# A change to a kernel

A Trainium2 kernel in raw Bass. Each change is traced through the code before it is run; then its result is given, and at the end why.

## The kernel

This version passes the check below. Parts that the changes do not touch are left out, as marked.

~~~python
from contextlib import ExitStack
import concourse.bass as bass
from concourse import mybir
F32 = mybir.dt.float32
F32R = mybir.dt.float32r
BF16 = mybir.dt.bfloat16
I32 = mybir.dt.int32
ALU = mybir.AluOpType
ACT = mybir.ActivationFunctionType
AX_X = mybir.AxisListType.X
ds = bass.ds
def cond_residual_layers(nc, x, subject, bias, adapter, w, W, A, Bm, scal, out):
    B, C, T = x.shape
    S = w.shape[0]
    K, R, _ = A.shape
    P = 128
    TC = T // P
    G = 4
    GR = G * R
    assert 2 * C == P and T % P == 0 and T * 4 == 2048 and GR <= 64 and K == S == 8
    PAIRS = B // 2
    MIXED = K // 2
    XR = 4
    OR = 4
    PR = 8
    L0_QUAD = 4
    HELD = 4
    W_SUBJECT, W_PLACE = 0, 2
    HEAD = 4
    BODY = 8
    BODIES = 6
    TAIL = HEAD + BODY * BODIES
    assert PAIRS == 64 and BODIES == K - 2 and TAIL % 4 == 0 and TAIL <= PAIRS - MIXED
    with ExitStack() as ctx:
        def sb(name, shape, dt=F32):
            return ctx.enter_context(nc.sbuf_tensor(name, shape, dt))
        def sem(name):
            return ctx.enter_context(nc.semaphore(name))
        m_hi = sb("m_hi", [P, K * TC * T], F32R)
        m_lo = sb("m_lo", [P, K * TC * T], F32R)
        b_parts = sb("b_parts", [P, T], F32R)
        a_f = sb("a_f", [GR, T])
        a_parts = sb("a_parts", [P, T], F32R)
        b_nat = sb("b_nat", [P, K, TC * R])
        b_dup = sb("b_dup", [P, TC, P // G, G])
        o_ring = sb("o_ring", [P, OR, T])
# ... lines 47 to 55 left out
        low = m_f
        ident = sb("ident", [P, P])
        before = sb("before", [P, P])
# ... lines 59 to 64 left out
        neg = sb("neg", [P, 2])
# ... lines 66 to 79 left out
        batch = sb("batch", [1, B], I32)
        table = sb("table", [1, PAIRS * 4], I32)
        order = sb("order", [1, K], I32)
        with nc.sbuf_tensor("wt", [P, TC, T], F32) as wt, nc.sbuf_tensor("x_ring", [P, XR, T], F32) as x_ring:
            pass
        last_parts = sb("last_parts", [P, MIXED, TC, 2, 2, C], F32R)
        ps = ctx.enter_context(nc.psum_tensor("ps", [P, 8, 512], F32))
        FIRST = 2
        def b_bank(i):
            return 6 if isinstance(i, int) and i == 0 else 4
        def b_turned_at(i):
            return ps[:, b_bank(i), :].rearrange("p (c n) -> p n c", c=TC)
        def l0_count(j, u):
            if isinstance(j, int) and j < L0_QUAD:
                return j + 1
            return j - u % L0_QUAD + (2, 4)[u % 2]
        def l0_out(u):
            cols = TC * C * (u // 2 % 2)
            return ps[:, 6 * (u % 2):6 * (u % 2) + 2, cols:cols + TC * C]
# ... lines 99 to 106 left out
        scal_ready = sem("scal_ready")
        consts = sem("consts")
        consts_b = sem("consts_b")
        zeroed = sem("zeroed")
# ... lines 111 to 126 left out
        b_dupped = sem("b_dupped")
        b_turned = sem("b_turned")
        b_rounded = sem("b_rounded")
        b_ready = sem("b_ready")
        warmed = sem("warmed")
        a_in = sem("a_in")
        a_rounded = sem("a_rounded")
        a_ready = sem("a_ready")
        m_summed = sem("m_summed")
        m_added = sem("m_added")
        m_hi_ready = sem("m_hi_ready")
        m_ready = sem("m_ready")
# ... lines 139 to 150 left out
        low_ready = sem("low_ready")
        rest_zeroed = sem("rest_zeroed")
# ... lines 153 to 155 left out
        odd_out = [sem(f"odd_out{i}") for i in range(OR)]
        def at_least(eng, s, v):
            if not isinstance(v, int) or v > 0:
                eng.wait_ge(s, v)
        def pairs(eng, step, head=HEAD):
            for j in range(head):
                step(j, j, None)
            with eng.Fori(0, BODIES) as n:
                for u in range(BODY):
                    step(n * BODY + (head + u), (head + u) % 8, n)
            for j in range(head + BODY * BODIES, PAIRS):
                step(j, j % 8, None)
        def tiles_of(j, u, n):
            if n is not None:
                return {6: [(n + 2, 0)], 7: [(n + 2, 1)], 0: [(n + 2, 2)], 1: [(n + 2, 3)]}.get(u, [])
            return {1: [(1, 0), (1, 1)], 2: [(1, 2), (1, 3)]}.get(j, [])
        def sums_of(j, u, n):
            if n is not None:
                return {7: [(n + 2, 0)], 0: [(n + 2, 1)], 1: [(n + 2, 2)], 2: [(n + 2, 3)]}.get(u, [])
            return {2: [(1, 0), (1, 1)], 3: [(1, 2), (1, 3)]}.get(j, [])
        def n_of_mixed(j):
            return j - (PAIRS - MIXED) if isinstance(j, int) and j >= PAIRS - MIXED else None
        def words(eng, regs, where, most):
            eng.load(regs, where)
            return [eng.snap(r, min_val=0, max_val=most) for r in regs]
        def load_half(eng, slot, half, b, landed):
            eng.dma_start(x_ring[C * half:C * half + C, slot, :], x[ds(b, 1)]
                          .rearrange("b c t -> (b c) t")).then_inc(landed, 16)
        def load_x(eng, slot, b, landed):
            for half in range(2):
                load_half(eng, slot, half, b[half], landed)
        def after(j, u, each):
            return j * (each // XR) + (each - each // XR * (u % XR))
        block = ctx.enter_context(nc.Block())
        @block.sync
        def _(sp):
            with nc.allow_non_contiguous_dma(reason="indices, one per partition"):
                sp.dma_start(ids_i[:, 0:1], adapter.rearrange("(b a) -> b a", a=1)).then_inc(ids_in, 16)
            sp.dma_start(w_nat[:, 0, :], W[0:P, :]).then_inc(w_in[0], 16)
            sp.dma_start(p_all[:], w.rearrange("s c d -> c s d")).then_inc(w0_in, 16)
            sp.dma_start(w_nat[:, 1, :], W[P:2 * P, :]).then_inc(w_in[1], 16)
            regs = [sp.alloc_register(f"sp_word{i}") for i in range(2 * L0_QUAD)]
            def load_a(i):
                k, = words(sp, regs[:1], order[0:1, ds(i, 1)], K - 1)
                at_least(sp, a_ready, i)
                sp.dma_start(a_f[:], A[ds(k, 1)].rearrange("k r t -> r k t").to_broadcast([R, G, T])).then_inc(a_in, 16)
            def load_quad(j):
                b = words(sp, regs, batch[0:1, ds(j * 2, 2 * L0_QUAD)], B - 1)
                first = isinstance(j, int) and j == XR
                for i in range(L0_QUAD - 1) if first else (0, 2, 1, 3):
                    sp.wait_ge(l0_done, i + 1 if first else j - XR + (1, 3, 2, 4)[i])
                    load_x(sp, i, b[2 * i:2 * i + 2], x_in)
            sp.wait_ge(order_ready, 1)
            load_a(0)
            sp.wait_ge(batches_ready, 1)
            b = words(sp, regs, batch[0:1, 0:2 * L0_QUAD], B - 1)
            for i in range(2):
                load_half(sp, i, 0, b[2 * i], x_first[i])
            for i in range(2, XR):
                load_x(sp, i, b[2 * i:2 * i + 2], x_first[i])
            load_a(1)
            load_quad(XR)
            def step(j, u, n):
                if n is not None and u == 0:
                    load_a(n + 2)
                if u % L0_QUAD == 2 and (not isinstance(j, int) or j + XR + 2 < PAIRS):
                    load_quad(j + XR + 2)
                b, = words(sp, regs[:1], batch[0:1, ds(j * 2, 1)], B - 1)
                sp.wait_ge(out_ready, j + 1)
                sp.dma_start(out[ds(b, 1)].rearrange("b c t -> (b c) t"),
                             o_ring[0:C, u % OR, :]).then_inc(even_out[u % OR], 16)
            pairs(sp, step, 0)
            for slot in range(OR):
                sp.wait_ge(even_out[slot], 16 * (PAIRS // OR))
                sp.wait_ge(odd_out[slot], 16 * (PAIRS // OR))
        @block.gpsimd
        def _(pool):
            nc.gpsimd.iota(iota_i[:], [[1, B]], base=0, channel_multiplier=0).then_inc(consts, 1)
            nc.gpsimd.iota(pid_i[:], [[0, 1]], base=0, channel_multiplier=1).then_inc(consts, 1)
            nc.gpsimd.memset(ones[:], 1.0).then_inc(consts, 1)
            nc.gpsimd.memset(ident[:], 0.0).then_inc(consts, 1)
            pool.wait_ge(consts, 4)
            nc.gpsimd.affine_select(out=before[:], in_=ones[:], compare_op=ALU.is_gt, fill=0.0, base=0,
                                    pattern=[[1, P]], channel_multiplier=-1).then_inc(consts, 1)
            nc.gpsimd.affine_select(out=ident[:], in_=ident[:], compare_op=ALU.not_equal, fill=1.0, base=0,
                                    pattern=[[-1, P]], channel_multiplier=1).then_inc(consts, 1)
            pool.wait_ge(bnat_in, 16)
            regs = [pool.alloc_register(f"pool_word{i}") for i in range(2)]
            def dup_b(i):
                k, = words(pool, regs[:1], order[0:1, ds(i, 1)], K - 1)
                if isinstance(i, int) and i == 0:
                    pool.wait_ge(zeroed, 1)
                    pool.wait_ge(scal_ready, 1)
                at_least(pool, b_turned, i)
                nc.gpsimd.tensor_tensor(b_dup[:, :, 0:R, :],
                                        b_nat[:, ds(k, 1), :].rearrange("p k (c r) -> p (k c) r", c=TC)
                                        .unsqueeze(3).to_broadcast([P, TC, R, G]),
                                        scal_all[:, ds(k, 1)].unsqueeze(2).unsqueeze(3).to_broadcast([P, TC, R, G]),
                                        ALU.mult).then_inc(b_dupped, 1)
            pool.wait_ge(order_ready, 1)
            dup_b(0)
            pool.wait_ge(b_dupped, 1)
            pool.wait_ge(others_ready, 2)
            def step(j, u, n):
                slot = u % PR
                at_least(pool, x1_ready, j - (PR - 1 if n is None else min(PR - 1, HEAD - 1 + (u - HEAD) % BODY)))
                s = words(pool, regs, table[0:1, ds(j * 4 + W_SUBJECT, 2)], S - 1)
                if n is None and j == 0:
                    pool.wait_ge(p_ready, 1)
                def place_p(half):
                    rows = slice(C * half, C * half + C)
                    nc.gpsimd.tensor_copy(p_pair[rows, slot, :], p_all[:, ds(s[half], 1), :]
                                          .rearrange("p s d -> p (s d)")).then_inc(pair_ready, 1)
                at_least(pool, pair_ready, j * 4)
                place_p(1)
                pool.wait_ge(pair_ready, j * 4 + 1)
                place_p(0)
                if isinstance(j, int) and j == 0:
                    pool.wait_ge(bias_in, 16)
                for half in range(2):
                    nc.gpsimd.tensor_copy(bias_pair[:, slot, C * half:C * half + C], bias_all[:, ds(s[half], 1), :]
                                          .rearrange("p s d -> p (s d)")).then_inc(pair_ready, 1)
                if n is None and j == HEAD - 1:
                    dup_b(1)
                    pool.wait_ge(b_dupped, 2)
                if n is not None and u == 7:
                    dup_b(n + 2)
                    pool.wait_ge(b_dupped, n + 3)
            pairs(pool, step)
        @block.vector
        def _(dve):
            steps = [0]
            def did(ins):
                steps[0] += 1
                ins.then_inc(dve_step, 1)
                return steps[0]
            def need(number):
                dve.wait_ge(dve_step, number)
            def tt(o, a, b, op):
                return did(nc.vector.tensor_tensor(o, a, b, op))
# ... lines 296 to 300 left out
            did(nc.vector.tensor_copy(vals[:, 0:1], pid_i[:]))
            nc.vector.memset(b_dup[:], 0.0).then_inc(zeroed, 1)
            bits = [did(nc.vector.tensor_scalar(bits_i[:, part:part + 1], pid_i[:], 2 - part, None, ALU.bitwise_and))
                    for part in range(2)]
            need(bits[1])
            for part in range(2):
                nc.vector.tensor_scalar(neg[:, part:part + 1], bits_i[:, part:part + 1], -0.5 - 0.5 * part, None,
                                        ALU.mult).then_inc(zeroed, 1)
            dve.wait_ge(consts, 6)
            nc.vector.tensor_copy(ones_b[:], ones[:]).then_inc(consts_b, 1)
            nc.vector.tensor_copy(before_b[:], before[:]).then_inc(consts_b, 1)
            nc.vector.tensor_copy(ident_b[:], ident[:]).then_inc(consts_b, 1)
            nc.vector.memset(a_parts[GR:P, :].bitcast(F32), 0.0).then_inc(zeroed, 1)
            dve.wait_ge(ids_in, 16)
            need(iota_done)
            nc.vector.tensor_scalar(onehot[:], iota[:, 0:K], ids_i[:, 0:1], None, ALU.is_equal).then_inc(oh_ready, 1)
# ... lines 317 to 338 left out
            nc.vector.scalar_tensor_tensor(out=firsts[:], in0=iota[:, 0:K], scalar=place_of,
                                           in1=was_first.to_broadcast([P, K]),
                                           op0=ALU.is_equal, op1=ALU.mult).then_inc(firsts_ready, 1)
            need(even_done)
            ahead_done = did(nc.vector.scalar_tensor_tensor(out=picked[:, 3], in0=key[:], scalar=own_key, in1=even[:],
# ... lines 344 to 365 left out
            dve.wait_ge(batches_tabled, 1)
            nc.vector.tensor_copy(batch[:], ps[0:1, 1, 0:B]).then_inc(batches_ready, 1)
            dve.wait_ge(others_tabled, 1)
            rows_of = table[:].rearrange("a (j e) -> a j e", e=4)
            nc.vector.tensor_copy(rows_of[:, :, W_SUBJECT:W_SUBJECT + 2], ps[0:1, 7, B:2 * B]
                                  .rearrange("a (j h) -> a j h", h=2)).then_inc(others_ready, 1)
            nc.vector.tensor_copy(rows_of[:, :, W_PLACE:W_PLACE + 2], ps[0:1, 7, 2 * B:3 * B]
                                  .rearrange("a (j h) -> a j h", h=2)).then_inc(others_ready, 1)
            def a_split(i):
                dve.wait_ge(a_rounded, i + 1)
                nc.vector.scalar_tensor_tensor(out=a_parts[0:GR, :], in0=a_parts[0:GR, :], scalar=neg[0:GR, 0:1], in1=a_f[:],
                                               op0=ALU.mult, op1=ALU.add).then_inc(a_ready, 1)
            def b_split(i):
                dve.wait_ge(b_rounded, i + 1)
                nc.vector.scalar_tensor_tensor(out=b_parts[:], in0=b_parts[:], scalar=neg[:, 1:2], in1=b_turned_at(i),
                                               op0=ALU.mult, op1=ALU.add).then_inc(b_ready, 1)
            def m_add(t, chunk):
                dve.wait_ge(m_summed, t + 1)
                dve.wait_ge(m_ready, t - 1)
                nc.vector.tensor_tensor(m_f[:, chunk % 2], ps[:, 4 + chunk % 2, :], wt[:, chunk, :],
                                        ALU.add).then_inc(m_added, 1)
            def m_split(t, chunk):
                dve.wait_ge(m_hi_ready, t + 1)
                cols = ds(t * T, T) if not isinstance(t, int) else slice(t * T, t * T + T)
                nc.vector.tensor_tensor(m_lo[:, cols], m_f[:, chunk % 2], m_hi[:, cols], ALU.subtract).then_inc(m_ready, 1)
            def m_split_first(chunk):
                dve.wait_ge(m_hi_ready, chunk + 1)
                cols = slice(chunk * T, chunk * T + T)
                nc.vector.tensor_tensor(m_lo[:, cols], ps[:, FIRST + chunk, :], m_hi[:, cols],
                                        ALU.subtract).then_inc(m_ready, 1)
            def x1_add(j, u):
                dve.wait_ge(l0_done, l0_count(j, u))
                at_least(dve, x1_lo_ready, j - 1)
                if n_of_mixed(j) is not None:
                    at_least(dve, last_lo_ready, n_of_mixed(j) - 1)
                nc.vector.tensor_tensor(x1[:, u % 2].rearrange("p c (h d) -> p c h d", h=2),
                                        l0_out(u).rearrange("p h (c d) -> p c h d", c=TC),
                                        bias_pair[:, u % PR, :].rearrange("p (h d) -> p h d", h=2).unsqueeze(1)
                                        .to_broadcast([P, TC, 2, C]), ALU.add).then_inc(x1_ready, 1)
            def x1_split(j, u):
                dve.wait_ge(x1_hi_ready, j + 1)
                nc.vector.tensor_tensor(x1_lo[:, u % HELD], x1[:, u % 2], x1_hi[:, u % HELD],
                                        ALU.subtract).then_inc(x1_lo_ready, 1)
                if n_of_mixed(j) is not None:
                    dve.wait_ge(last_hi_ready, n_of_mixed(j) + 1)
                    parts = last_parts[:, n_of_mixed(j)]
                    nc.vector.tensor_tensor(parts[:, :, :, 1], x1[:, u % 2].rearrange("p c (h d) -> p c h d", h=2),
                                            parts[:, :, :, 0], ALU.subtract).then_inc(last_lo_ready, 1)
            def sum_out(j, u):
                i = n_of_mixed(j)
                dve.wait_ge(even_out[u % OR], after(j - OR, u, 16))
                dve.wait_ge(odd_out[u % OR], after(j - OR, u, 16))
                dve.wait_ge(l1_done, j + 1)
                dve.wait_ge(low_ready, 2 * i + 1)
                nc.vector.tensor_tensor(o_ring[0:C, u % OR, :], ps[0:C, 2 + u % 2, :], low[0:C, 0],
                                        ALU.add).then_inc(out_ready, 1)
                dve.wait_ge(l1_odd_done[i], 1)
                dve.wait_ge(rest_zeroed, 1)
                dve.wait_ge(low_ready, 2 * i + 2)
                nc.vector.tensor_tensor(o_ring[C:2 * C, u % OR, :], ps[0:C, 4 + u % 2, :], low[0:C, 1],
                                        ALU.add).then_inc(out_odd_ready, 1)
            dve.wait_ge(zeroed, 4)
            dve.wait_ge(w0_in, 16)
            nc.vector.tensor_tensor(p_all[:], p_all[:], ident[0:C, 0:C].unsqueeze(1).to_broadcast([C, S, C]),
                                    ALU.add).then_inc(p_ready, 1)
            dve.wait_ge(b_turned, 1)
            nc.vector.tensor_copy(b_parts[:], b_turned_at(0)).then_inc(b_rounded, 1)
            b_split(0)
            dve.wait_ge(wt_turned, 1)
            nc.vector.tensor_copy(wt[:, 0, :], ps[:, FIRST, :]).then_inc(wt_copied_too, 1)
            a_split(0)
            x1_add(0, 0)
# ... lines 438 to 450 left out
            def step(j, u, n):
                early = isinstance(j, int) and j < 2
                if n is None and j == TAIL:
                    nc.vector.memset(ps[0:C, 4:6, :], 0.0).then_inc(rest_zeroed, 1)
                for place_at, chunk in sums_of(j, u, n):
                    m_add(place_at * TC + chunk, chunk)
                for ahead in {1: (), 2: (2, 3)}.get(u % L0_QUAD, (3,)):
                    if not early and (not isinstance(j, int) or j + ahead < PAIRS):
                        x1_add(j + ahead, u + ahead)
                if not early and (not isinstance(j, int) or j + 2 < PAIRS):
                    x1_split(j + 2, u + 2)
                for place_at, chunk in sums_of(j, u, n):
                    m_split(place_at * TC + chunk, chunk)
                if n is not None and u == HEAD + 1:
                    a_split(n + 2)
                    b_split(n + 2)
                if n_of_mixed(j) is not None:
                    sum_out(j, u)
            pairs(dve, step)
        @block.scalar
        def _(act):
# ... lines 472 to 477 left out
            act.dma_start(bias_all[:], bias.rearrange("s d -> (s d)").rearrange("(a n) -> a n", a=1)
                          .to_broadcast([P, S * C]).rearrange("p (s d) -> p s d", s=S)).then_inc(bias_in, 16)
            regs = [act.alloc_register(f"act_word{i}") for i in range(4)]
            last_places = [[act.alloc_register(f"act_place{i}_{half}") for half in range(2)] for i in range(MIXED)]
            last_odd = [act.alloc_register(f"act_odd{i}") for i in range(MIXED)]
            last_batches = []
            act.wait_ge(consts, 3)
            nc.scalar.activation(x1[:, 0, 0, 0:1], ones[:, 0:1], ACT.Copy).then_inc(warmed, 1)
            def a_round(i):
                act.wait_ge(a_in, 16 + i * 16)
                at_least(act, m_summed, i * TC)
                nc.scalar.activation(a_parts[0:GR, :], a_f[:], ACT.Copy).then_inc(a_rounded, 1)
            def b_round(i):
                act.wait_ge(b_turned, i + 1)
                at_least(act, m_summed, i * TC)
                nc.scalar.activation(b_parts[:], b_turned_at(i), ACT.Copy).then_inc(b_rounded, 1)
            def m_round_first(chunk):
                act.wait_ge(m_summed, chunk + 1)
                nc.scalar.activation(m_hi[:, chunk * T:chunk * T + T], ps[:, FIRST + chunk, :],
                                     ACT.Copy).then_inc(m_hi_ready, 1)
            def m_round(t, chunk):
                act.wait_ge(m_added, t - TC + 1)
                cols = ds(t * T, T) if not isinstance(t, int) else slice(t * T, t * T + T)
                nc.scalar.activation(m_hi[:, cols], m_f[:, chunk % 2], ACT.Copy).then_inc(m_hi_ready, 1)
            def x1_round(j, u):
                act.wait_ge(x1_ready, j + 1)
                at_least(act, l1_done, j - HELD + 1)
                nc.scalar.activation(x1_hi[:, u % HELD], x1[:, u % 2], ACT.Copy).then_inc(x1_hi_ready, 1)
                if n_of_mixed(j) is not None:
                    act.wait_ge(m_added, (K - 1) * TC)
                    act.wait_ge(l0_done, PAIRS)
                    nc.scalar.activation(last_parts[:, n_of_mixed(j), :, :, 0], x1[:, u % 2].rearrange("p c (h d) -> p c h d", h=2),
                                         ACT.Copy).then_inc(last_hi_ready, 1)
            def copy_out(j, u):
                at_least(act, even_out[u % OR], after(j - OR, u, 16))
                at_least(act, odd_out[u % OR], after(j - OR, u, 16))
                act.wait_ge(l1_done, j + 1)
                nc.scalar.activation(o_ring[:, u % OR, :], ps[:, 2 + u % 2, :], ACT.Copy).then_inc(out_ready, 1)
            def copy_low(j, u):
                i = n_of_mixed(j)
                at_least(act, out_odd_ready, i)
                with act.If_ne(last_places[i][0], last_places[i][1]):
                    for half in range(2):
                        act.wait_ge(low_done[half][i], 1)
                        nc.scalar.activation(low[0:C, half], ps[C:2 * C, 2 + 2 * half + u % 2, :],
                                             ACT.Copy).then_inc(low_ready, 1)
                with act.Else():
                    nc.scalar.activation(low[0:C, 0], a_parts[C:2 * C, :].bitcast(F32), ACT.Copy).then_inc(low_ready, 1)
                    act.wait_ge(l1_done, j + 1)
                    nc.scalar.activation(low[0:C, 1], ps[C:2 * C, 2 + u % 2, :], ACT.Copy).then_inc(low_ready, 1)
            def store_odd(j, u, b):
                if n_of_mixed(j) is None:
                    act.wait_ge(out_ready, j + 1)
                else:
                    act.wait_ge(out_odd_ready, n_of_mixed(j) + 1)
                act.dma_start(out[ds(b, 1)].rearrange("b c t -> (b c) t"),
                              o_ring[C:2 * C, u % OR, :]).then_inc(odd_out[u % OR], 16)
            def copy_wt(c):
                act.wait_ge(wt_turned, c + 1)
                nc.scalar.activation(wt[:, c, :], ps[:, FIRST + c, :], ACT.Copy).then_inc(wt_copied, 1)
            act.wait_ge(order_summed, 1)
            nc.scalar.activation(order[:], ps[0:1, 7, 0:K], ACT.Copy).then_inc(order_ready, 1)
            act.wait_ge(scal_spread, 1)
            nc.scalar.activation(scal_all[:], ps[:, 6, 0:K], ACT.Copy).then_inc(scal_ready, 1)
            act.wait_ge(batches_ready, 1)
            b = words(act, regs, batch[0:1, 0:4], B - 1)
# ... lines 544 to 546 left out
            copy_wt(1)
            copy_wt(2)
            copy_wt(3)
            m_round_first(0)
            act.wait_ge(warmed, 1)
            x1_round(0, 0)
            m_round_first(1)
# ... lines 554 to 562 left out
            def step(j, u, n):
                sums_first = u % L0_QUAD == 2
                if sums_first:
                    for place_at, chunk in sums_of(j, u, n):
                        m_round(place_at * TC + chunk, chunk)
                if not isinstance(j, int) or 2 <= j < PAIRS - 2:
                    x1_round(j + 2, u + 2)
                if not sums_first:
                    for place_at, chunk in sums_of(j, u, n):
                        m_round(place_at * TC + chunk, chunk)
                if n is not None and u == HEAD:
                    a_round(n + 2)
                    b_round(n + 2)
                if n_of_mixed(j) is None:
                    b, = words(act, regs[:1], batch[0:1, ds(j * 2 + 1, 1)], B - 1)
                    copy_out(j, u)
                    store_odd(j, u, b)
                else:
                    copy_low(j, u)
                    store_odd(j, u, last_batches[n_of_mixed(j)])
                if isinstance(j, int) and PAIRS - 2 * MIXED <= j < PAIRS - MIXED:
                    i = j - (PAIRS - 2 * MIXED)
                    words(act, last_places[i], table[0:1, ds((j + MIXED) * 4 + W_PLACE, 2)], K - 1)
                    last_batches.extend(words(act, last_odd[i:i + 1], batch[0:1, ds((j + MIXED) * 2 + 1, 1)], B - 1))
            pairs(act, step)
        @block.tensor
        def _(pe):
# ... lines 590 to 592 left out
            nc.tensor.matmul(ps[:, 0, 0:K], ones_b[:], onehot[:], start=True, stop=True)
            nc.tensor.matmul(ps[:, 0, K:2 * K], before_b[:], onehot[:], start=True, stop=True).then_inc(counted, 1)
            def turn_w(o, c):
                nc.tensor.matmul(ps[:, FIRST + c, o * P:o * P + P], w_nat[:, o, c * P:c * P + P], ident[:],
                                 is_transpose=True, start=o == 0, stop=False)
            def turn_b(i):
                pe.wait_ge(b_dupped, i + 1)
                if not isinstance(i, int):
                    pe.wait_ge(m_added, i * TC - 1 - TC)
                elif i == 0:
                    pe.wait_ge(scal_ready, 1)
                else:
                    pe.wait_ge(m_ready, TC)
                for c in range(TC):
                    mm = nc.tensor.transpose(ps[:, b_bank(i), c * P:c * P + P],
                                             b_dup[:, c].rearrange("p r g -> p (r g)"), ident[:])
                mm.then_inc(b_turned, 1)
            pe.wait_ge(firsts_ready, 1)
            nc.tensor.matmul(ps[0:1, 7, 0:K], vals[:, 3:4], firsts[:], start=True, stop=True).then_inc(order_summed, 1)
            pe.wait_ge(scal_in, 16)
            nc.tensor.matmul(ps[:, 6, 0:K], ones[0:1, :], scal_row[:], start=True, stop=True).then_inc(scal_spread, 1)
            pe.wait_ge(place_ready, 1)
            nc.tensor.matmul(ps[0:1, 1, 0:B], vals[:, 0:1], place[:], start=True, stop=True).then_inc(batches_tabled, 1)
            pe.wait_ge(order_ready, 1)
            pe.wait_ge(vals_ready, 2)
# ... lines 618 to 632 left out
            def m_product_first(chunk):
                if chunk == 0:
                    pe.wait_ge(wt_copied_too, 1)
                else:
                    pe.wait_ge(wt_copied, chunk)
                nc.tensor.matmul(ps[:, FIRST + chunk, :], a_parts[:, chunk * P:chunk * P + P], b_parts[:],
                                 start=False, stop=True, skip_group_check=True).then_inc(m_summed, 1)
            def m_product(t, chunk):
                at_least(pe, m_added, t - TC - 1)
                nc.tensor.matmul(ps[:, 4 + chunk % 2, :], a_parts[:, chunk * P:chunk * P + P], b_parts[:],
                                 start=True, stop=True).then_inc(m_summed, 1)
            def first_inputs(j):
                pe.wait_ge(x_first[j], 32)
                pe.wait_ge(pair_ready, j * 4 + 4)
                at_least(pe, x1_ready, j - 1)
            def quad_inputs(j):
                pe.wait_ge(x_in, j * 32)
                pe.wait_ge(pair_ready, j * 4 + 4 * L0_QUAD)
                pe.wait_ge(x1_ready, j)
            def layer0(j, u):
                slot = u % XR
                x1_t = l0_out(u)
                for c in range(TC):
                    for side in range(2):
                        for half in range(2):
                            rows = slice(C * half, C * half + C)
                            at = c * P + side * C
                            mm = nc.tensor.matmul(x1_t[side * C:side * C + C, half, c * C:c * C + C],
                                                  x_ring[rows, slot, at:at + C], p_pair[rows, u % PR, :],
                                                  start=True, stop=True)
                mm.then_inc(l0_done, 1)
            def l0_at(j, u):
                if u % L0_QUAD == 2 and (not isinstance(j, int) or j + 2 < PAIRS):
                    return (2, 4, 3, 5)
                return ()
            def layer1_inputs(j):
                pe.wait_ge(x1_lo_ready, j + 1)
                at_least(pe, out_ready, j - 1)
                if n_of_mixed(j) is not None:
                    pe.wait_ge(last_lo_ready, n_of_mixed(j) + 1)
                    at_least(pe, out_odd_ready, n_of_mixed(j) - 1)
            def m_tile(m, k, c):
                return m[:, ds(k * (TC * T) + c * T, T)]
# ... lines 676 to 688 left out
            def layer1_apart(j, u, k):
                i = n_of_mixed(j)
                parts = last_parts[:, i]
                for half in range(2):
# ... lines 693 to 697 left out
                    for c in range(TC):
                        mm = nc.tensor.matmul(ps[0:C, bank, :], parts[:, c, half, 0], m_tile(m_lo, k[half], c),
                                              start=False, stop=c == TC - 1, skip_group_check=True)
                    mm.then_inc((l1_done, l1_odd_done[i])[half], 1)
            regs = [pe.alloc_register(f"pe_word{i}") for i in range(2)]
            pe.wait_ge(others_ready, 2)
            first_slot, = words(pe, regs[:1], table[0:1, W_PLACE:W_PLACE + 1], K - 1)
            first_inputs(0)
            layer0(0, 0)
            pe.wait_ge(a_ready, 1)
            pe.wait_ge(b_ready, 1)
            for c in range(TC):
                m_product_first(c)
# ... lines 711 to 713 left out
            def step(j, u, n):
                mixed = n_of_mixed(j) is not None
                l0_pairs = l0_at(j, u)
                if l0_pairs:
                    quad_inputs(j + 2)
                if n is None and j == 0:
                    k = [first_slot]
                else:
                    k = words(pe, regs[:2 if mixed else 1], table[0:1, ds(j * 4 + W_PLACE, 2 if mixed else 1)], K - 1)
                for i in l0_pairs:
                    layer0(j + i, u + i)
                if n is not None and u == HEAD:
                    turn_b(n + 2)
                if n is not None and u == HEAD + 2:
                    pe.wait_ge(m_ready, n * TC + 2 * TC)
                if n is None and j == TAIL + 1:
                    pe.wait_ge(m_ready, K * TC)
                    pe.wait_ge(rest_zeroed, 1)
                layer1_inputs(j)
                if mixed:
                    with pe.If_ne(regs[0], regs[1]):
                        layer1_apart(j, u, k)
                    with pe.Else():
                        layer1(j, u, k[0])
                else:
                    layer1(j, u, k[0], tiles_awaited=n is None and j == 0)
                if n is None and j == 0:
                    turn_b(1)
                for place_at, chunk in tiles_of(j, u, n):
                    pe.wait_ge(a_ready, place_at + 1)
                    pe.wait_ge(b_ready, place_at + 1)
                    m_product(place_at * TC + chunk, chunk)
            pairs(pe, step)
_INS = ['x', 'itok_B_0_7', 'fside_8xS_0', 'itok_B_0_6', 'L0_cond_weights', 'L1_cond_W', 'L1_cond_A', 'L1_cond_Bm',
        'L1_cond_scalings']
_OUTS = [((128, 64, 512), 'float32')]
def kernel(**inputs):
# ... lines 751 to 756 left out
    for name in _INS:
        a = _np.ascontiguousarray(inputs[name])
        arrays[f"in_{name}_dram"] = a
        args.append(nc.dram_tensor(f"in_{name}_dram", a.shape, _mybir.dt.from_np(a.dtype), kind="ExternalInput").ap())
    for i, (shape, dtype) in enumerate(_OUTS):
        dt = _mybir.dt.from_np(_np.dtype(dtype))
        args.append(nc.dram_tensor(f"out_{i}_dram", shape, dt, kind="ExternalOutput").ap())
# ... lines 764 to 767 left out
~~~

## The check

Each version is built for the chip and then run in the instruction-level simulator with its race detector on. The run must end, and the outputs must be finite and agree with the reference within bounds. A version can fail by a data race, a semaphore race, a deadlock, NaN or inf, wrong values, a read of memory that it has not written, or a refusal by the build. The simulator fills memory that was never written with NaN and refuses most reads of bytes that still belong to an earlier tile.

## Change 1, to the kernel above

~~~diff
--- before.py
+++ after.py
@@ -27,10 +27,10 @@
     HELD = 4
     W_SUBJECT, W_PLACE = 0, 2
     HEAD = 4
-    BODY = 8
-    BODIES = 6
+    BODY = 16
+    BODIES = 3
     TAIL = HEAD + BODY * BODIES
-    assert PAIRS == 64 and BODIES == K - 2 and TAIL % 4 == 0 and TAIL <= PAIRS - MIXED
+    assert PAIRS == 64 and 2 * BODIES == K - 2 and TAIL % 4 == 0 and TAIL <= PAIRS - MIXED
     with ExitStack() as ctx:
         def sb(name, shape, dt=F32):
             return ctx.enter_context(nc.sbuf_tensor(name, shape, dt))
@@ -39,8 +39,8 @@
         m_hi = sb("m_hi", [P, K * TC * T], F32R)
         m_lo = sb("m_lo", [P, K * TC * T], F32R)
         b_parts = sb("b_parts", [P, T], F32R)
-        a_f = sb("a_f", [GR, T])
-        a_parts = sb("a_parts", [P, T], F32R)
+        a_f = sb("a_f", [P, T])
+        a_parts = sb("a_parts", [P, 2, T], F32R)
         b_nat = sb("b_nat", [P, K, TC * R])
         b_dup = sb("b_dup", [P, TC, P // G, G])
         o_ring = sb("o_ring", [P, OR, T])
@@ -162,17 +162,21 @@
                 step(j, j, None)
             with eng.Fori(0, BODIES) as n:
                 for u in range(BODY):
-                    step(n * BODY + (head + u), (head + u) % 8, n)
+                    step(n * BODY + (head + u), (head + u) % BODY, n)
             for j in range(head + BODY * BODIES, PAIRS):
                 step(j, j % 8, None)
         def tiles_of(j, u, n):
             if n is not None:
-                return {6: [(n + 2, 0)], 7: [(n + 2, 1)], 0: [(n + 2, 2)], 1: [(n + 2, 3)]}.get(u, [])
+                return {6: [(n * 2 + 2, 0)], 7: [(n * 2 + 2, 1)], 8: [(n * 2 + 2, 2)], 9: [(n * 2 + 2, 3)],
+                        14: [(n * 2 + 3, 0)], 15: [(n * 2 + 3, 1)], 0: [(n * 2 + 3, 2)], 1: [(n * 2 + 3, 3)]}.get(u, [])
             return {1: [(1, 0), (1, 1)], 2: [(1, 2), (1, 3)]}.get(j, [])
         def sums_of(j, u, n):
             if n is not None:
-                return {7: [(n + 2, 0)], 0: [(n + 2, 1)], 1: [(n + 2, 2)], 2: [(n + 2, 3)]}.get(u, [])
+                return {7: [(n * 2 + 2, 0)], 8: [(n * 2 + 2, 1)], 9: [(n * 2 + 2, 2)], 10: [(n * 2 + 2, 3)],
+                        15: [(n * 2 + 3, 0)], 0: [(n * 2 + 3, 1)], 1: [(n * 2 + 3, 2)], 2: [(n * 2 + 3, 3)]}.get(u, [])
             return {2: [(1, 0), (1, 1)], 3: [(1, 2), (1, 3)]}.get(j, [])
+        def half_of(u, n):
+            return 0 if n is None or HEAD + 2 <= u < HEAD + 6 else 1
         def n_of_mixed(j):
             return j - (PAIRS - MIXED) if isinstance(j, int) and j >= PAIRS - MIXED else None
         def words(eng, regs, where, most):
@@ -195,10 +199,10 @@
             sp.dma_start(p_all[:], w.rearrange("s c d -> c s d")).then_inc(w0_in, 16)
             sp.dma_start(w_nat[:, 1, :], W[P:2 * P, :]).then_inc(w_in[1], 16)
             regs = [sp.alloc_register(f"sp_word{i}") for i in range(2 * L0_QUAD)]
-            def load_a(i):
+            def load_a(i, half=0):
                 k, = words(sp, regs[:1], order[0:1, ds(i, 1)], K - 1)
-                at_least(sp, a_ready, i)
-                sp.dma_start(a_f[:], A[ds(k, 1)].rearrange("k r t -> r k t").to_broadcast([R, G, T])).then_inc(a_in, 16)
+                at_least(sp, a_ready, i if isinstance(i, int) else i - half)
+                sp.dma_start(a_f[GR * half:GR * half + GR, :], A[ds(k, 1)].rearrange("k r t -> r k t").to_broadcast([R, G, T])).then_inc(a_in, 16)
             def load_quad(j):
                 b = words(sp, regs, batch[0:1, ds(j * 2, 2 * L0_QUAD)], B - 1)
                 first = isinstance(j, int) and j == XR
@@ -217,7 +221,8 @@
             load_quad(XR)
             def step(j, u, n):
                 if n is not None and u == 0:
-                    load_a(n + 2)
+                    for half in range(2):
+                        load_a(n * 2 + (2 + half), half)
                 if u % L0_QUAD == 2 and (not isinstance(j, int) or j + XR + 2 < PAIRS):
                     load_quad(j + XR + 2)
                 b, = words(sp, regs[:1], batch[0:1, ds(j * 2, 1)], B - 1)
@@ -241,19 +246,19 @@
                                     pattern=[[-1, P]], channel_multiplier=1).then_inc(consts, 1)
             pool.wait_ge(bnat_in, 16)
             regs = [pool.alloc_register(f"pool_word{i}") for i in range(2)]
-            def dup_b(i):
+            def dup_b(i, turns, half=0):
                 k, = words(pool, regs[:1], order[0:1, ds(i, 1)], K - 1)
                 if isinstance(i, int) and i == 0:
                     pool.wait_ge(zeroed, 1)
                     pool.wait_ge(scal_ready, 1)
-                at_least(pool, b_turned, i)
-                nc.gpsimd.tensor_tensor(b_dup[:, :, 0:R, :],
+                at_least(pool, b_turned, turns)
+                nc.gpsimd.tensor_tensor(b_dup[:, :, R * half:R * half + R, :],
                                         b_nat[:, ds(k, 1), :].rearrange("p k (c r) -> p (k c) r", c=TC)
                                         .unsqueeze(3).to_broadcast([P, TC, R, G]),
                                         scal_all[:, ds(k, 1)].unsqueeze(2).unsqueeze(3).to_broadcast([P, TC, R, G]),
                                         ALU.mult).then_inc(b_dupped, 1)
             pool.wait_ge(order_ready, 1)
-            dup_b(0)
+            dup_b(0, 0)
             pool.wait_ge(b_dupped, 1)
             pool.wait_ge(others_ready, 2)
             def step(j, u, n):
@@ -276,11 +281,12 @@
                     nc.gpsimd.tensor_copy(bias_pair[:, slot, C * half:C * half + C], bias_all[:, ds(s[half], 1), :]
                                           .rearrange("p s d -> p (s d)")).then_inc(pair_ready, 1)
                 if n is None and j == HEAD - 1:
-                    dup_b(1)
+                    dup_b(1, 1)
                     pool.wait_ge(b_dupped, 2)
                 if n is not None and u == 7:
-                    dup_b(n + 2)
-                    pool.wait_ge(b_dupped, n + 3)
+                    for half in range(2):
+                        dup_b(n * 2 + (2 + half), n + 2, half)
+                    pool.wait_ge(b_dupped, n * 2 + 4)
             pairs(pool, step)
         @block.vector
         def _(dve):
@@ -310,7 +316,8 @@
             nc.vector.tensor_copy(ones_b[:], ones[:]).then_inc(consts_b, 1)
             nc.vector.tensor_copy(before_b[:], before[:]).then_inc(consts_b, 1)
             nc.vector.tensor_copy(ident_b[:], ident[:]).then_inc(consts_b, 1)
-            nc.vector.memset(a_parts[GR:P, :].bitcast(F32), 0.0).then_inc(zeroed, 1)
+            for half in range(2):
+                nc.vector.memset(a_parts[GR - GR * half:P - GR * half, half, :].bitcast(F32), 0.0).then_inc(zeroed, 1)
             dve.wait_ge(ids_in, 16)
             need(iota_done)
             nc.vector.tensor_scalar(onehot[:], iota[:, 0:K], ids_i[:, 0:1], None, ALU.is_equal).then_inc(oh_ready, 1)
@@ -371,13 +378,14 @@
                                   .rearrange("a (j h) -> a j h", h=2)).then_inc(others_ready, 1)
             nc.vector.tensor_copy(rows_of[:, :, W_PLACE:W_PLACE + 2], ps[0:1, 7, 2 * B:3 * B]
                                   .rearrange("a (j h) -> a j h", h=2)).then_inc(others_ready, 1)
-            def a_split(i):
+            def a_split(i, half=0):
                 dve.wait_ge(a_rounded, i + 1)
-                nc.vector.scalar_tensor_tensor(out=a_parts[0:GR, :], in0=a_parts[0:GR, :], scalar=neg[0:GR, 0:1], in1=a_f[:],
-                                               op0=ALU.mult, op1=ALU.add).then_inc(a_ready, 1)
-            def b_split(i):
-                dve.wait_ge(b_rounded, i + 1)
-                nc.vector.scalar_tensor_tensor(out=b_parts[:], in0=b_parts[:], scalar=neg[:, 1:2], in1=b_turned_at(i),
+                rows = slice(GR * half, GR * half + GR)
+                nc.vector.scalar_tensor_tensor(out=a_parts[rows, half, :], in0=a_parts[rows, half, :], scalar=neg[rows, 0:1],
+                                               in1=a_f[rows, :], op0=ALU.mult, op1=ALU.add).then_inc(a_ready, 1)
+            def b_split(turn):
+                dve.wait_ge(b_rounded, turn + 1)
+                nc.vector.scalar_tensor_tensor(out=b_parts[:], in0=b_parts[:], scalar=neg[:, 1:2], in1=b_turned_at(turn),
                                                op0=ALU.mult, op1=ALU.add).then_inc(b_ready, 1)
             def m_add(t, chunk):
                 dve.wait_ge(m_summed, t + 1)
@@ -420,11 +428,11 @@
                 nc.vector.tensor_tensor(o_ring[0:C, u % OR, :], ps[0:C, 2 + u % 2, :], low[0:C, 0],
                                         ALU.add).then_inc(out_ready, 1)
                 dve.wait_ge(l1_odd_done[i], 1)
-                dve.wait_ge(rest_zeroed, 1)
+                dve.wait_ge(rest_zeroed, 2)
                 dve.wait_ge(low_ready, 2 * i + 2)
                 nc.vector.tensor_tensor(o_ring[C:2 * C, u % OR, :], ps[0:C, 4 + u % 2, :], low[0:C, 1],
                                         ALU.add).then_inc(out_odd_ready, 1)
-            dve.wait_ge(zeroed, 4)
+            dve.wait_ge(zeroed, 5)
             dve.wait_ge(w0_in, 16)
             nc.vector.tensor_tensor(p_all[:], p_all[:], ident[0:C, 0:C].unsqueeze(1).to_broadcast([C, S, C]),
                                     ALU.add).then_inc(p_ready, 1)
@@ -452,6 +460,7 @@
                 early = isinstance(j, int) and j < 2
                 if n is None and j == TAIL:
                     nc.vector.memset(ps[0:C, 4:6, :], 0.0).then_inc(rest_zeroed, 1)
+                    nc.vector.memset(low[0:C, 0], 0.0).then_inc(rest_zeroed, 1)
                 for place_at, chunk in sums_of(j, u, n):
                     m_add(place_at * TC + chunk, chunk)
                 for ahead in {1: (), 2: (2, 3)}.get(u % L0_QUAD, (3,)):
@@ -462,7 +471,8 @@
                 for place_at, chunk in sums_of(j, u, n):
                     m_split(place_at * TC + chunk, chunk)
                 if n is not None and u == HEAD + 1:
-                    a_split(n + 2)
+                    for half in range(2):
+                        a_split(n * 2 + (2 + half), half)
                     b_split(n + 2)
                 if n_of_mixed(j) is not None:
                     sum_out(j, u)
@@ -479,18 +489,18 @@
                           .to_broadcast([P, S * C]).rearrange("p (s d) -> p s d", s=S)).then_inc(bias_in, 16)
             regs = [act.alloc_register(f"act_word{i}") for i in range(4)]
             last_places = [[act.alloc_register(f"act_place{i}_{half}") for half in range(2)] for i in range(MIXED)]
-            last_odd = [act.alloc_register(f"act_odd{i}") for i in range(MIXED)]
-            last_batches = []
+            last_regs = [act.alloc_register(f"act_batch{i}") for i in range(2 * MIXED)]
             act.wait_ge(consts, 3)
             nc.scalar.activation(x1[:, 0, 0, 0:1], ones[:, 0:1], ACT.Copy).then_inc(warmed, 1)
-            def a_round(i):
+            def a_round(i, half=0):
                 act.wait_ge(a_in, 16 + i * 16)
-                at_least(act, m_summed, i * TC)
-                nc.scalar.activation(a_parts[0:GR, :], a_f[:], ACT.Copy).then_inc(a_rounded, 1)
-            def b_round(i):
-                act.wait_ge(b_turned, i + 1)
-                at_least(act, m_summed, i * TC)
-                nc.scalar.activation(b_parts[:], b_turned_at(i), ACT.Copy).then_inc(b_rounded, 1)
+                at_least(act, m_summed, i * TC - half * TC)
+                rows = slice(GR * half, GR * half + GR)
+                nc.scalar.activation(a_parts[rows, half, :], a_f[rows, :], ACT.Copy).then_inc(a_rounded, 1)
+            def b_round(turn):
+                act.wait_ge(b_turned, turn + 1)
+                at_least(act, m_summed, turn * TC if isinstance(turn, int) else turn * (2 * TC) - 2 * TC)
+                nc.scalar.activation(b_parts[:], b_turned_at(turn), ACT.Copy).then_inc(b_rounded, 1)
             def m_round_first(chunk):
                 act.wait_ge(m_summed, chunk + 1)
                 nc.scalar.activation(m_hi[:, chunk * T:chunk * T + T], ps[:, FIRST + chunk, :],
@@ -516,15 +526,15 @@
             def copy_low(j, u):
                 i = n_of_mixed(j)
                 at_least(act, out_odd_ready, i)
+                act.wait_ge(rest_zeroed, 2)
                 with act.If_ne(last_places[i][0], last_places[i][1]):
                     for half in range(2):
                         act.wait_ge(low_done[half][i], 1)
                         nc.scalar.activation(low[0:C, half], ps[C:2 * C, 2 + 2 * half + u % 2, :],
                                              ACT.Copy).then_inc(low_ready, 1)
                 with act.Else():
-                    nc.scalar.activation(low[0:C, 0], a_parts[C:2 * C, :].bitcast(F32), ACT.Copy).then_inc(low_ready, 1)
                     act.wait_ge(l1_done, j + 1)
-                    nc.scalar.activation(low[0:C, 1], ps[C:2 * C, 2 + u % 2, :], ACT.Copy).then_inc(low_ready, 1)
+                    nc.scalar.activation(low[0:C, 1], ps[C:2 * C, 2 + u % 2, :], ACT.Copy).then_inc(low_ready, 2)
             def store_odd(j, u, b):
                 if n_of_mixed(j) is None:
                     act.wait_ge(out_ready, j + 1)
@@ -547,6 +557,7 @@
             copy_wt(1)
             copy_wt(2)
             copy_wt(3)
+            last_batches = words(act, last_regs, batch[0:1, B - 2 * MIXED:B], B - 1)
             m_round_first(0)
             act.wait_ge(warmed, 1)
             x1_round(0, 0)
@@ -571,19 +582,19 @@
                     for place_at, chunk in sums_of(j, u, n):
                         m_round(place_at * TC + chunk, chunk)
                 if n is not None and u == HEAD:
-                    a_round(n + 2)
+                    for half in range(2):
+                        a_round(n * 2 + (2 + half), half)
                     b_round(n + 2)
+                if n is None and j == 2:
+                    for i in range(MIXED):
+                        words(act, last_places[i], table[0:1, ds((PAIRS - MIXED + i) * 4 + W_PLACE, 2)], K - 1)
                 if n_of_mixed(j) is None:
                     b, = words(act, regs[:1], batch[0:1, ds(j * 2 + 1, 1)], B - 1)
                     copy_out(j, u)
                     store_odd(j, u, b)
                 else:
                     copy_low(j, u)
-                    store_odd(j, u, last_batches[n_of_mixed(j)])
-                if isinstance(j, int) and PAIRS - 2 * MIXED <= j < PAIRS - MIXED:
-                    i = j - (PAIRS - 2 * MIXED)
-                    words(act, last_places[i], table[0:1, ds((j + MIXED) * 4 + W_PLACE, 2)], K - 1)
-                    last_batches.extend(words(act, last_odd[i:i + 1], batch[0:1, ds((j + MIXED) * 2 + 1, 1)], B - 1))
+                    store_odd(j, u, last_batches[2 * n_of_mixed(j) + 1])
             pairs(act, step)
         @block.tensor
         def _(pe):
@@ -596,13 +607,15 @@
                 nc.tensor.matmul(ps[:, FIRST + c, o * P:o * P + P], w_nat[:, o, c * P:c * P + P], ident[:],
                                  is_transpose=True, start=o == 0, stop=False)
             def turn_b(i):
-                pe.wait_ge(b_dupped, i + 1)
                 if not isinstance(i, int):
-                    pe.wait_ge(m_added, i * TC - 1 - TC)
-                elif i == 0:
-                    pe.wait_ge(scal_ready, 1)
+                    pe.wait_ge(b_dupped, i * 2)
+                    pe.wait_ge(m_added, i * (2 * TC) - (3 * TC + 1))
                 else:
-                    pe.wait_ge(m_ready, TC)
+                    pe.wait_ge(b_dupped, i + 1)
+                    if i == 0:
+                        pe.wait_ge(scal_ready, 1)
+                    else:
+                        pe.wait_ge(m_ready, TC)
                 for c in range(TC):
                     mm = nc.tensor.transpose(ps[:, b_bank(i), c * P:c * P + P],
                                              b_dup[:, c].rearrange("p r g -> p (r g)"), ident[:])
@@ -635,11 +648,11 @@
                     pe.wait_ge(wt_copied_too, 1)
                 else:
                     pe.wait_ge(wt_copied, chunk)
-                nc.tensor.matmul(ps[:, FIRST + chunk, :], a_parts[:, chunk * P:chunk * P + P], b_parts[:],
+                nc.tensor.matmul(ps[:, FIRST + chunk, :], a_parts[:, 0, chunk * P:chunk * P + P], b_parts[:],
                                  start=False, stop=True, skip_group_check=True).then_inc(m_summed, 1)
-            def m_product(t, chunk):
+            def m_product(t, chunk, half):
                 at_least(pe, m_added, t - TC - 1)
-                nc.tensor.matmul(ps[:, 4 + chunk % 2, :], a_parts[:, chunk * P:chunk * P + P], b_parts[:],
+                nc.tensor.matmul(ps[:, 4 + chunk % 2, :], a_parts[:, half, chunk * P:chunk * P + P], b_parts[:],
                                  start=True, stop=True).then_inc(m_summed, 1)
             def first_inputs(j):
                 pe.wait_ge(x_first[j], 32)
@@ -724,8 +737,8 @@
                     layer0(j + i, u + i)
                 if n is not None and u == HEAD:
                     turn_b(n + 2)
-                if n is not None and u == HEAD + 2:
-                    pe.wait_ge(m_ready, n * TC + 2 * TC)
+                if n is not None and u in (HEAD + 2, HEAD + 10):
+                    pe.wait_ge(m_ready, n * (2 * TC) + (2 + half_of(u, n)) * TC)
                 if n is None and j == TAIL + 1:
                     pe.wait_ge(m_ready, K * TC)
                     pe.wait_ge(rest_zeroed, 1)
@@ -741,8 +754,8 @@
                     turn_b(1)
                 for place_at, chunk in tiles_of(j, u, n):
                     pe.wait_ge(a_ready, place_at + 1)
-                    pe.wait_ge(b_ready, place_at + 1)
-                    m_product(place_at * TC + chunk, chunk)
+                    pe.wait_ge(b_ready, place_at + 1 if n is None else n + 3)
+                    m_product(place_at * TC + chunk, chunk, half_of(u, n))
             pairs(pe, step)
 _INS = ['x', 'itok_B_0_7', 'fside_8xS_0', 'itok_B_0_6', 'L0_cond_weights', 'L1_cond_W', 'L1_cond_A', 'L1_cond_Bm',
         'L1_cond_scalings']
~~~

### Trace

1. Diff by hunk.
- `BODY = 16`, `BODIES = 3`: loop shape; TAIL stays 52.
- `a_f` becomes [P, T] and `a_parts` becomes [P, 2, T].
- `pairs`, `tiles_of`, `sums_of`, `half_of`: two places per trip.
- SP: `load_a(i, half)` goes to the rows of `a_f` for that half, semaphores `a_ready`, `a_in`; two calls at u == 0.
- Pool: `dup_b(i, turns, half)`, `b_dup`, `b_dupped`, `b_turned`.
- DVE: two memsets of `a_parts` (`zeroed` 5), `a_split`, `b_split`, `rest_zeroed` 2, memset of `low[0:C, 0]`.
- Act: `a_round`, `b_round`, `copy_low`, `last_regs`, `last_places` read at j == 2.
- PE: `turn_b` waits, `m_product` half, `m_ready` waits, `b_ready` target.

2. Loop indices. On engines with head 4, `(head + u) % BODY` runs 4..15, 0..3 and j = 16n+4.., so u = j mod 16. The ring and bank uses of u are mod 2, 4 or 8, all dividing 16. SP has head 0: j = 16n+u for 0..47, then a static tail from 48. Pool's wait at n=0 is `x1_ready` >= 1 for u = 4..8 and never goes negative. The rings hold.

3. Shapes. Half 1 uses rows GR..2GR, and the second memset covers 0..P-GR. These cover all 128 rows only for GR = 64 (R = 16). R is not printed; `GR <= 64` and b_dup's 32 columns of r agree with 16, and the passing memset of rows GR..P then starts at 64. With GR = 64, half 0 has rows 64..127 zero and half 1 has rows 0..63 zero. `neg` depends on the partition number's low two bits, so rows 64.. carry the same pattern.

4. b path. `b_dupped` is 2 after the head, then 2n+4 per trip. `turn_b(n+2)` waits `i * 2` = 4, 6, 8 for n = 0, 1, 2, matching. Pool's `turns` = n+2 is met by the earlier turns. Could PE at j = 16n+4 starve Pool, which dups after j = 16n+7? Pool's condition there is `x1_ready` >= 16n+1, and layer 0 has already run for pairs up to 16n+7, so it advances. Bank 4: `i * 8 - 13` gives 8n+3. Place 2n+1, chunk 2 is the (8n+3)-th `m_added`, so bank 4 has been read. Closed.

5. Act reuse waits. `a_round(2n+2, 0)` wants `m_summed` >= 8n+8; `a_round(2n+3, 1)` wants (2n+3)*4-4 = 8n+8; `b_round(n+2)` wants 8n+8. All products of places 0..2n+1 have then read both operands. `a_rounded` targets are 2n+3 and 2n+4; `b_rounded` and `b_ready` n+3. All match. The half memset on DVE precedes `a_ready` increments that PE and Act depend on.

6. `a_in`. After `load_a(0)` and `load_a(1)` the count is 32; the second waits `at_least(sp, a_ready, i)` = 1, so those two never overlap. At SP j = 0, n = 0:
- `load_a(2, 0)`: waits `a_ready` >= 2, issues a DMA to a_f rows 0..63, += 16.
- `load_a(3, 1)`: waits `a_ready` >= `i - half` = 2, already met, issues a DMA to rows 64..127, += 16.
Nothing on SP waits for the first before the second is issued. Act at u == 4 runs `act.wait_ge(a_in, 16 + i * 16)` with i = 2, that is 48, then reads `a_f[0:64]`; afterwards 64 for rows 64..127.

7. Does 48 mean that the first DMA landed? The count is 32 plus up to 16 single increments from each of two DMAs. The Trainium skill's DMA page says that a DMA's engines finish independently, that completion is not FIFO per issuing engine, and that two DMAs in flight sharing a semaphore let a wait for the first be met partly by the second's increments. So 48 can be reached by, say, 10 from the first and 6 from the second. Could another chain order it? Act reaches u == 4 through `m_summed`, `b_turned`, `l1_done` and `out_ready`. SP's x loads and stores use `x_first`, `x_in` and `even_out`, separate semaphores; none waits for `a_in`. Only Act waits on `a_in` in the printed lines. The wait of 64 comes after the read of rows 0..63. So the wait at 48 has two possible sources of increments. The same occurs at n = 1 (80) and n = 2 (112). The passing code gives concurrent DMAs `even_out[slot]` and `w_in[0]`, `w_in[1]` of their own, and `quad_inputs` waits only on a full total. This suspicion stays open as a fault.

8. DVE `zeroed`: 1 + 2 + 2 = 5, matches. `rest_zeroed`: the ps memset makes 1, the low memset 2; PE's wait for 1 covers ps since DVE is in order. `low` aliases `m_f`: the last m_split is at j = 50 and waits `m_hi_ready`, so Act has finished reading before the memset at j = 52.

9. `copy_low` Else no longer rewrites `low[0:C, 0]`. Would an If pair followed by an Else pair leave a stale value? Yes in that order, giving wrong values. The If pairs need adapters with odd counts left over; the table construction is left out, so whether these always come last is not visible. With them last, the zero survives until the first If. Increments: Else adds 2 once, and the targets 2i+1 and 2i+2 are still met; the memset is covered by DVE's own order. Possible only, and later than step 6.

10. PE waits. `m_ready` at u = 6 is 8n+8 and at u = 14 is 8n+12, one place per eight pairs as before. Tiles at u 6..9 take half 0 and 14, 15, 0, 1 take half 1, agreeing with `half_of`. `m_product` with t = 8 wants `m_added` >= 3, the previous product in bank 4.

11. `last_batches` is read after `batches_ready`. `last_places` at j == 2 follows `l1_done`, which PE reaches only after `others_ready` 2. Act registers grow from 16 to 20; no limit for them is printed. SBUF grows by 2048 bytes per partition in a_parts; `a_f` already reserved its bytes on all partitions. The total cannot be formed. layer1 and layer1_apart are partly left out.

12. Weighing. Counts, banks and reuse close. The one definite fault is `a_in`: two DMAs in flight from the first SP trip and a wait on the half-way total. It exists on every schedule as a missing order, so the detector should meet it at Act's first in-loop `a_round`. It could be reported as a data race on a_f, but its root is a wait that different increments can meet. The stale `low` ranks below. The forecast is a semaphore race.

Verdict before the run: it fails with a semaphore race (chance of passing: 8 in 100).

### Result

The version failed with a semaphore race.

~~~text
SemaphoreRace: Activation (I-2888) waits for semaphore $136 a_in >= 48, which can be met by SP (I-193) (incremented it to 48) and also by SP (I-208) (incremented it to 64): on hardware the wait may pass after either.
~~~

## Trying a fix

Step 7 found this: SP's I-193 and I-208 are the first trip's two `load_a` DMAs, and Activation's I-2888 is `a_round` waiting for 48 on `a_in`. Both in-loop waits must ask for the full total, 64 + 32n; head waits stay at 16 and 32.

~~~diff
--- before.py
+++ after.py
@@ -494,5 +494,5 @@
             nc.scalar.activation(x1[:, 0, 0, 0:1], ones[:, 0:1], ACT.Copy).then_inc(warmed, 1)
             def a_round(i, half=0):
-                act.wait_ge(a_in, 16 + i * 16)
+                act.wait_ge(a_in, 16 + i * 16 if isinstance(i, int) else i * 16 + (32 - 16 * half))
                 at_least(act, m_summed, i * TC - half * TC)
                 rows = slice(GR * half, GR * half + GR)
~~~

Both in-loop waits become 64, 96 and 128, so both DMAs are counted before either half of `a_f` is read. The next trip's DMAs wait for `a_ready` >= 2n + 4, which follows both waits, so no uncounted increment can intrude and no deadlock arises. No space is added. The remaining risk is the unreached tail: the `Else` path's increment of 2 and the zero kept in `low`. It looks sound but rests partly on lines left out. Chance of passing: 83 in 100.

The patched version passed the check.

The run confirms that waiting for 64, 96 and 128 ends the race in the simulator; the patched version was not run on a chip. The patch cures the fault, since both DMAs must land before either half of `a_f` is read. It gives up rounding rows 0..63 while the second load is in flight; one semaphore per half would keep that. The pass does not show which branch of `copy_low` each mixed pair took.

## Why change 1 failed

The deciding rule is stated by the message and by the Trainium skill's DMA page: DMAs in flight on one semaphore can fill each other's count. That page reports stale data observed on trn2 in such a case, so a chip could read old or partial rows of `a_f`.

Before the change, `at_least(sp, a_ready, i)` made each load wait until the previous one had been consumed, so only one was in flight.

The trace in hindsight. The forecast was right. Steps 6 and 7 decided it and hold.

Step 3 inferred R = 16, which is not printed. Step 9 rested on left-out table construction. Its doubt, an If pair followed by an Else pair reading a stale `low[0:C, 0]`, stands unchanged in the patched version; that pass shows only that the checked run did not expose it. The pass also shows that the register growth and the SBUF space left open in step 11 were accepted by build and simulator.

Step 9 names the wrong order for the memset of `low[0:C, 0]`: DVE's program order alone does not make a later DVE read of it safe. Act runs `act.wait_ge(rest_zeroed, 2)` before it raises `low_ready`, and DVE waits for `low_ready` before it reads `low`; that chain orders the memset before the read.

To carry over. When a change lets two DMAs on one semaphore be in flight together, check each wait on it: a wait for the first one's total can be met partly by the second, so wait for the sum of both, use separate semaphores, or hold the second DMA until the first has landed or the wait has passed.
